# Embedding lookups, pairwise feature dot products and a three-layer top network

A Trainium2 kernel in raw Bass, and a series of changes to it. Each change is traced through the code, then its result is given.

The kernel scores 512 samples in four tiles of 128. Eight small tables are read by one-hot matmuls for the whole batch, and the other eighteen by indirect DMAs from GpSimd into `rows`, six groups a tile, which the tensor engine transposes through two `ps_cols` buffers into `cols`. For each tile the tensor engine forms every sample's Gram matrix in `ps_gram`, the vector engine rearranges it into `inter`, and the scalar engine packs the pairs for `layers`, whose fills transpose the next tile's groups. Semaphores order the engines: `group_gathered` and `group_transposed` pass the groups on, `cols_by_act`, `cols_by_dve` and `looked_up_in_cols` release `gram`, and `y_free` guards the output column. The counts rise over the whole run, so the waits in the tile loops are written in terms of the tile index or the turn.

## The inputs

The reference program's inputs, by name, type and shape:

~~~text
r_dense_features: float32 [512, 128]
ids: int32 [512, 26]
tbl_0: float32 [1250, 128]
tbl_1: float32 [12500, 128]
tbl_2: float32 [12500, 128]
tbl_3: float32 [1000, 128]
tbl_4: float32 [1250, 128]
tbl_5: float32 [1250, 128]
tbl_6: float32 [1250, 128]
tbl_7: float32 [1250, 128]
tbl_8: float32 [125000, 128]
tbl_9: float32 [12500, 128]
tbl_10: float32 [1250, 128]
tbl_11: float32 [1250, 128]
tbl_12: float32 [12500, 128]
tbl_13: float32 [1250, 128]
tbl_14: float32 [12500, 128]
tbl_15: float32 [1000, 128]
tbl_16: float32 [1000, 128]
tbl_17: float32 [12500, 128]
tbl_18: float32 [12500, 128]
tbl_19: float32 [1000, 128]
tbl_20: float32 [12500, 128]
tbl_21: float32 [1250, 128]
tbl_22: float32 [1000, 128]
tbl_23: float32 [1250, 128]
tbl_24: float32 [1250, 128]
tbl_25: float32 [1250, 128]
W_top1: float32 [607, 512]
b_top1: float32 [512]
W_top2: float32 [512, 256]
b_top2: float32 [256]
W_top3: float32 [256, 1]
~~~

## The kernel

This version passes the check below.

~~~python
import numpy as np
import concourse.bass as bass
from concourse import mybir
from contextlib import ExitStack
TABLE_ROWS = [1250, 12500, 12500, 1000, 1250, 1250, 1250, 1250, 125000, 12500, 1250, 1250, 12500, 1250, 12500,
              1000, 1000, 12500, 12500, 1000, 12500, 1250, 1000, 1250, 1250, 1250]
TABLES = len(TABLE_ROWS)
FEATS = TABLES + 1
DIM = 128
BATCH = 512
ROWS = 128
TILES = BATCH // ROWS
H1, H2 = 512, 256
PAIRS = FEATS * (FEATS - 1) // 2
LOOKED_UP = [3, 15, 16, 19, 22, 0, 4, 5]
GATHERED = [n for n in range(TABLES) if n not in LOOKED_UP]
NL, NGA = len(LOOKED_UP), len(GATHERED)
GROUP = 4
DENSE_GROUP = 3
DENSE = NL + GROUP * DENSE_GROUP
ORDER = [n + 1 for n in LOOKED_UP + GATHERED]
ORDER.insert(DENSE, 0)
SHIFTS = FEATS // 2
CHUNKS = 3
CHUNK_F = FEATS // CHUNKS
CHUNK = CHUNK_F * SHIFTS
LP = 125
LP_MAIN = 120
def pair_rows():
    iu, ju = np.triu_indices(FEATS, k=1)
    row = {(int(a), int(b)): n for n, (a, b) in enumerate(zip(iu, ju))}
    rows = []
    for f in range(FEATS):
        for k in range(1, SHIFTS + 1):
            a, b = ORDER[f], ORDER[(f + k) % FEATS]
            rows.append(row[min(a, b), max(a, b)])
    return rows
def build(nc, dense, ids_gather, ids_lookup, tables, w_dense, w_pairs, b1, w2, b2, w3, out):
    fp32 = mybir.dt.float32
    fp32r = mybir.dt.float32r
    i32 = mybir.dt.int32
    ALU = mybir.AluOpType
    ACT = mybir.ActivationFunctionType
    Q = 32
    QUADS = ROWS // Q
    FIRST = NL
    GROUPS = [list(range(g, min(g + GROUP, FEATS - 1))) for g in range(FIRST, FEATS - 1, GROUP)] + [[FEATS - 1]]
    NG = len(GROUPS)
    BY_ACT, BY_DVE = [0, 1, 4], [2, 3, 5]
    assert sorted(BY_ACT + BY_DVE) == list(range(NG)) and DENSE_GROUP in BY_DVE
    TBUF = 4
    PBUF = 3
    WARM_UP = 14
    NBUF = 3
    ACT_CHUNKS = 2
    AHEAD = 2
    WHERE_FIRST = {2: 0, 3: 1, 4: 2, 5: 3}
    WHERE = {0: 0, 1: 1, 2: 2, 3: 3, 4: 4, 5: 4}
    AFTER = [min(g + 1, NL - 2) for g in range(NG)] + [NL - 2, NL - 1]
    K1 = H1 // 128
    WRAPPED = FEATS + SHIFTS
    COUNTS = [TABLE_ROWS[n] // LP for n in LOOKED_UP]
    CMAX = max(COUNTS)
    assert all(c * LP == TABLE_ROWS[n] for c, n in zip(COUNTS, LOOKED_UP))
    ctx = ExitStack()
    with ctx:
        def sb(name, shape, dt=fp32):
            return ctx.enter_context(nc.sbuf_tensor(name, shape, dt))
        def ps(name, shape, dt=fp32):
            return ctx.enter_context(nc.psum_tensor(name, shape, dt))
        def sem(name):
            return ctx.enter_context(nc.semaphore(name))
        zeros = sb("zeros", [128, 512], mybir.dt.bfloat16)
        identity = sb("identity", [128, 128])
        row_of = {c: sb(f"row_of{c}", [LP, c]) for c in sorted(set(COUNTS))}
        ids_now = sb("ids_now", [ROWS, 2, NGA], i32)
        w_dense_2 = sb("w_dense_2", [DIM, 2, H1])
        w_dense_sum = sb("w_dense_sum", [DIM, H1])
        w_pairs_sb = sb("w_pairs_sb", [CHUNK + 1, CHUNKS, H1])
        w2_sb = sb("w2_sb", [128, K1, H2])
        b2_sb = sb("b2_sb", [ROWS, H2])
        w3_sb = sb("w3_sb", [ROWS, H2])
        ids_wide = sb("ids_wide", [LP, NL, BATCH], i32)
        table = [sb(f"table{i}", [LP, CMAX, DIM]) for i in range(TBUF)]
        table_high = [sb(f"table_high{i}", [LP, CMAX, DIM], fp32r) for i in range(PBUF)]
        table_low = [sb(f"table_low{i}", [LP, CMAX, DIM], fp32r) for i in range(PBUF)]
        one_hot = [sb(f"one_hot{i}", [LP, CMAX, BATCH], fp32r) for i in range(NBUF)]
        distance = sb("distance", [LP, ACT_CHUNKS, BATCH])
        one = sb("one", [LP, 1])
        looked_up = sb("looked_up", [DIM, NL, BATCH])
        rows = sb("rows", [ROWS, FEATS - FIRST, DIM])
        cols = sb("cols", [DIM, FEATS, ROWS])
        inter = sb("inter", [ROWS, WRAPPED * 32])
        packed = sb("packed", [ROWS, PAIRS])
        pairs = sb("pairs", [CHUNK + 1, CHUNKS, ROWS])
        h1_cols = sb("h1_cols", [128, K1, ROWS])
        h2 = sb("h2", [ROWS, H2])
        h2_w3 = sb("h2_w3", [ROWS, H2])
        y = sb("y", [ROWS, 1])
        ps_cols = [ps(f"ps_cols{i}", [DIM, GROUP, ROWS]) for i in range(2)]
        ps_gram = ps("ps_gram", [128, 2, 512])
        bank = [ps(f"bank{i}", [128, 512]) for i in range(4)]
        ps_lookup = bank[0:2]
        ps_h1 = [bank[n][:, 0:ROWS] for n in range(K1)]
        ps_pairs = [bank[K1 - 1][0:CHUNK, 0:ROWS], ps_gram[0:CHUNK, 0, 0:ROWS], ps_gram[0:CHUNK, 1, 0:ROWS]]
        ps_h2 = bank[0][:, 0:H2]
        ids_loaded = [sem(f"ids_loaded{i}") for i in range(2)]
        ids_wide_loaded = [sem(f"ids_wide_loaded{i}") for i in range(NL)]
        table_loaded = [sem(f"table_loaded{i}") for i in range(NL)]
        weights_loaded = sem("weights_loaded")
        dense_loaded = sem("dense_loaded")
        group_gathered = [sem(f"group_gathered{g}") for g in range(NG)]
        groups_begun = sem("groups_begun")
        zeros_ready = sem("zeros_ready")
        identity_zeroed = sem("identity_zeroed")
        identity_ready = sem("identity_ready")
        row_of_ready = sem("row_of_ready")
        ones_ready = sem("ones_ready")
        gram_pads_ready = sem("gram_pads_ready")
        w_dense_ready = sem("w_dense_ready")
        high_ready = sem("high_ready")
        low_ready = sem("low_ready")
        one_hot_by_dve = sem("one_hot_by_dve")
        one_hots_by_act = sem("one_hots_by_act")
        distance_ready = sem("distance_ready")
        one_ready = sem("one_ready")
        lookup_summed = sem("lookup_summed")
        lookup_copied = sem("lookup_copied")
        group_transposed = sem("group_transposed")
        cols_by_dve = sem("cols_by_dve")
        cols_by_act = sem("cols_by_act")
        looked_up_in_cols = sem("looked_up_in_cols")
        dense_multiplied = sem("dense_multiplied")
        gram_ready = sem("gram_ready")
        inter_ready = sem("inter_ready")
        packed_ready = sem("packed_ready")
        pairs_transposed = sem("pairs_transposed")
        pairs_ready = sem("pairs_ready")
        h1_summed = sem("h1_summed")
        h1_ready = sem("h1_ready")
        h2_summed = sem("h2_summed")
        h2_biased = sem("h2_biased")
        y_ready = sem("y_ready")
        y_free = sem("y_free")
        out_stored = sem("out_stored")
        inter_at = inter[:, 0:1]
        def inter_pairs(c):
            return bass.AP(inter_at.tensor, inter_at.offset + 32 + 33 * CHUNK_F * c,
                           [list(inter_at.ap[0]), [33, CHUNK_F], [32, SHIFTS]])
        block = ctx.enter_context(nc.Block())
        @block.sync
        def _(sp):
            def load_ids(t):
                sp.dma_start(ids_now[:, t % 2, :], ids_gather[t * ROWS:(t + 1) * ROWS, :])\
                  .then_inc(ids_loaded[t % 2], 16)
            def load_dense(t):
                sp.dma_start(rows[:, DENSE - FIRST, :], dense[t * ROWS:(t + 1) * ROWS, :]).then_inc(dense_loaded, 16)
            def store(t):
                sp.wait_ge(y_ready, t + 1)
                sp.dma_start(out[t * ROWS:(t + 1) * ROWS, :], y[:, :]).then_inc(out_stored, 16)
                sp.wait_ge(out_stored, 16 * (t + 1))
                sp.sem_inc(y_free, 1)
            load_ids(0)
            for i in range(NL):
                c = COUNTS[i]
                if i >= TBUF:
                    sp.wait_ge(low_ready, i - TBUF + 1)
                sp.dma_start(ids_wide[:, i, :], ids_lookup[i:i + 1, :].to_broadcast([LP, BATCH]))\
                  .then_inc(ids_wide_loaded[i], 16)
                sp.dma_start(table[i % TBUF][0:LP_MAIN, 0:c, :],
                             tables[LOOKED_UP[i]][0:c * LP_MAIN, :].rearrange("(p c) d -> p c d", c=c))\
                  .then_inc(table_loaded[i], 16)
                sp.dma_start(table[i % TBUF][LP_MAIN:LP, 0:c, :],
                             tables[LOOKED_UP[i]][c * LP_MAIN:, :].rearrange("(p c) d -> p c d", c=c))\
                  .then_inc(table_loaded[i], 16)
                if i == 0:
                    load_ids(1)
                    load_dense(0)
            sp.dma_start(w_dense_2[:, :, :], w_dense.rearrange("(a p) n -> p a n", a=2)).then_inc(weights_loaded, 16)
            sp.dma_start(w_pairs_sb[0:CHUNK, :, :],
                         w_pairs.rearrange("(c p) n -> p c n", c=CHUNKS)).then_inc(weights_loaded, 16)
            sp.dma_start(w_pairs_sb[CHUNK:CHUNK + 1, CHUNKS - 1, :],
                         b1.rearrange("(a n) -> a n", a=1)).then_inc(weights_loaded, 16)
            sp.dma_start(w2_sb[:, :, :], w2.rearrange("(c p) n -> p c n", c=K1)).then_inc(weights_loaded, 16)
            sp.dma_start(b2_sb[:, :], b2.rearrange("(a n) -> a n", a=1).to_broadcast([ROWS, H2]))\
              .then_inc(weights_loaded, 16)
            sp.dma_start(w3_sb[:, :], w3.rearrange("n a -> a n").to_broadcast([ROWS, H2]))\
              .then_inc(weights_loaded, 16)
            sp.sem_inc(y_free, 1)
            for t in range(TILES):
                if t + 2 < TILES:
                    sp.wait_ge(group_transposed, NG + NG * (t + 1))
                    load_ids(t + 2)
                if t + 1 < TILES:
                    sp.wait_ge(group_transposed, NG + NG * t + DENSE_GROUP + 1)
                    load_dense(t + 1)
                if t > 0:
                    store(t - 1)
            store(TILES - 1)
        @block.gpsimd
        def _(pool):
            nc.gpsimd.memset(identity[:, :], 0.0).then_inc(identity_zeroed, 1)
            pool.wait_ge(identity_zeroed, 1)
            nc.gpsimd.affine_select(out=identity[:, :], in_=identity[:, :], compare_op=ALU.not_equal, fill=1.0,
                                    base=0, pattern=[[-1, 128]], channel_multiplier=1).then_inc(identity_ready, 1)
            for c, t in row_of.items():
                nc.gpsimd.iota(t[:, :], pattern=[[1, c]], base=0, channel_multiplier=c,
                               allow_small_or_imprecise_dtypes=True).then_inc(row_of_ready, 1)
            with pool.Fori(0, TILES // 2) as turn:
                for half in range(2):
                    t = turn * 2 + half
                    pool.wait_ge(ids_loaded[half], 16 * (turn + 1))
                    pool.sem_inc(groups_begun, 1)
                    for g, feats in enumerate(GROUPS):
                        pool.wait_ge(group_transposed, NG * t + g + 1)
                        pool.sem_inc(groups_begun, 1)
                        for f in feats:
                            if f == DENSE:
                                continue
                            n = f - FIRST - (f > DENSE)
                            nc.gpsimd.indirect_dma_start(
                                out=rows[:, f - FIRST, :], out_offset=None, in_=tables[GATHERED[n]][:, :],
                                in_offset=bass.IndirectOffsetOnAxis(ap=ids_now[:, half, n:n + 1], axis=0),
                            ).then_inc(group_gathered[g], 16)
        @block.tensor
        def _(pe):
            def keep_warm(n):
                for _ in range(n):
                    nc.tensor.matmul(bank[K1 - 1][:, :], zeros[:, 0:128], zeros[:, :], start=True, stop=True)
            def look_up(i):
                pe.wait_ge(high_ready, i + 1)
                pe.wait_ge(low_ready, i + 1)
                if i >= 2:
                    pe.wait_ge(lookup_copied, i - 1)
                for c in range(COUNTS[i]):
                    if c < COUNTS[i] - ACT_CHUNKS:
                        pe.wait_ge(one_hot_by_dve, sum(COUNTS[:i]) - i * ACT_CHUNKS + c + 1)
                    else:
                        pe.wait_ge(one_hots_by_act, i + 1)
                    for part in (table_high, table_low):
                        last = nc.tensor.matmul(ps_lookup[i % 2][:, :], part[i % PBUF][:, c, :], one_hot[i % NBUF][:, c, :],
                                                start=c == 0 and part is table_high,
                                                stop=c == COUNTS[i] - 1 and part is table_low)
                last.then_inc(lookup_summed, 1)
            def transpose_group(g, t):
                feats = GROUPS[g]
                if g == DENSE_GROUP:
                    pe.wait_ge(dense_loaded, 16 * (t + 1))
                    pe.wait_ge(group_gathered[g], 16 * (len(feats) - 1) * (t + 1))
                else:
                    pe.wait_ge(group_gathered[g], 16 * len(feats) * (t + 1))
                if g >= 2 or not isinstance(t, int) or t > 0:
                    before, tile = (g - 2, t) if g >= 2 else (max(x for x in range(NG) if x % 2 == g), t - 1)
                    copied, groups = (cols_by_act, BY_ACT) if before in BY_ACT else (cols_by_dve, BY_DVE)
                    pe.wait_ge(copied, len(groups) * tile + groups.index(before) + 1)
                for i, f in enumerate(feats):
                    last = nc.tensor.transpose(ps_cols[g % 2][:, i, :], rows[:, f - FIRST, :], identity[:, :])
                last.then_inc(group_transposed, 1)
            def gram(t):
                pe.wait_ge(cols_by_dve, len(BY_DVE) * (t + 1))
                pe.wait_ge(cols_by_act, len(BY_ACT) * (t + 1))
                pe.wait_ge(looked_up_in_cols, t + 2)
                for q in range(Q):
                    at = q % (Q // 2) * FEATS
                    for j in range(QUADS):
                        p = Q * j + q
                        last = nc.tensor.matmul(ps_gram[32 * j:32 * j + FEATS, q // (Q // 2), at:at + FEATS],
                                                cols[:, :, p], cols[:, :, p], start=True, stop=True,
                                                tile_position=(0, 32 * j))
                last.then_inc(gram_ready, 1)
            def layers(t, fill):
                def transpose_pairs(c):
                    pe.wait_ge(packed_ready, CHUNKS * t + c + 1)
                    nc.tensor.transpose(ps_pairs[c], packed[:, CHUNK * c:CHUNK * (c + 1)],
                                        identity[:, :]).then_inc(pairs_transposed, 1)
                def layer1_dense(n):
                    return nc.tensor.matmul(ps_h1[n], w_dense_sum[:, 128 * n:128 * (n + 1)], cols[:, DENSE, :],
                                            start=True, stop=False)
                def layer1(c, n):
                    k = CHUNK + (c == CHUNKS - 1)
                    return nc.tensor.matmul(ps_h1[n], w_pairs_sb[0:k, c, 128 * n:128 * (n + 1)], pairs[0:k, c, :],
                                            start=False, stop=c == CHUNKS - 1)
                pe.wait_ge(h2_biased, t + 1)
                for n in range(K1 - 1):
                    layer1_dense(n)
                fill(0)
                transpose_pairs(0)
                fill(1)
                pe.wait_ge(pairs_ready, CHUNKS * t + 1)
                layer1_dense(K1 - 1).then_inc(dense_multiplied, 1)
                for n in range(K1):
                    layer1(0, n)
                    if n == 0:
                        transpose_pairs(1)
                        transpose_pairs(2)
                for c in range(1, CHUNKS):
                    pe.wait_ge(pairs_ready, CHUNKS * t + c + 1)
                    for n in range(K1):
                        last = layer1(c, n)
                        if c == CHUNKS - 1:
                            last.then_inc(h1_summed, 1)
                    if c == 1:
                        fill(2)
                fill(3)
                for n in range(K1):
                    pe.wait_ge(h1_ready, K1 * t + n + 1)
                    last = nc.tensor.matmul(ps_h2, h1_cols[:, n, :], w2_sb[:, n, :], start=n == 0, stop=n == K1 - 1)
                last.then_inc(h2_summed, 1)
                fill(4)
            pe.wait_ge(zeros_ready, 1)
            keep_warm(WARM_UP)
            pe.wait_ge(identity_ready, 1)
            pe.sem_inc(group_transposed, NG)
            for n in range(NL):
                look_up(n)
                for k in range(NG + AHEAD):
                    if AFTER[k] == n:
                        transpose_group(k % NG, k // NG)
            pe.wait_ge(gram_pads_ready, 1)
            pe.wait_ge(w_dense_ready, 1)
            pe.wait_ge(lookup_copied, NL)
            def transpose_at(n, t, where):
                for g in where:
                    if where[g] == n:
                        transpose_group(g, t + 1)
                        if n == 4:
                            keep_warm(2)
                if n == 0:
                    keep_warm(3)
            gram(0)
            layers(0, lambda n: transpose_at(n, 0, WHERE_FIRST))
            with pe.Fori(1, TILES - 1) as t:
                gram(t)
                layers(t, lambda n: transpose_at(n, t, WHERE))
            gram(TILES - 1)
            layers(TILES - 1, lambda n: keep_warm(3) if n == 0 else None)
        @block.scalar
        def _(act):
            def copy_group(g, t):
                act.wait_ge(group_transposed, NG * (t + 1) + g + 1)
                nc.scalar.activation(cols[:, GROUPS[g][0]:GROUPS[g][-1] + 1, :],
                                     ps_cols[g % 2][:, 0:len(GROUPS[g]), :], ACT.Copy).then_inc(cols_by_act, 1)
            def copy_lookup(i):
                act.wait_ge(lookup_summed, i + 1)
                nc.scalar.activation(looked_up[:, i, :], ps_lookup[i % 2][:, :], ACT.Copy).then_inc(lookup_copied, 1)
            def measure_distance(i):
                first = COUNTS[i] - ACT_CHUNKS
                act.wait_ge(ids_wide_loaded[i], 16)
                if i == 0:
                    act.wait_ge(row_of_ready, len(row_of))
                else:
                    act.wait_ge(one_hots_by_act, i)
                for n in range(ACT_CHUNKS):
                    nc.scalar.activation(distance[:, n, :], ids_wide[:, i, :], ACT.Square, scale=-1.0,
                                         bias=row_of[COUNTS[i]][:, first + n:first + n + 1])\
                      .then_inc(distance_ready, 1)
            def one_hots_by_distance(i):
                if i == 0:
                    act.wait_ge(one_ready, 1)
                if i >= NBUF:
                    act.wait_ge(lookup_summed, i - NBUF + 1)
                act.wait_ge(distance_ready, (i + 1) * ACT_CHUNKS)
                nc.scalar.activation(one_hot[i % NBUF][:, COUNTS[i] - ACT_CHUNKS:COUNTS[i], :], distance[:, :, :],
                                     ACT.Relu, scale=-1.0, bias=one[:, :]).then_inc(one_hots_by_act, 1)
            def place_first(i, n):
                nc.scalar.activation(cols[:, i:i + n, :], looked_up[:, i:i + n, 0:ROWS], ACT.Copy)\
                  .then_inc(looked_up_in_cols, 1)
            def place_looked_up(t):
                at = t * ROWS
                src = looked_up[:, :, bass.ds(at, ROWS)] if not isinstance(t, int) else looked_up[:, :, at:at + ROWS]
                nc.scalar.activation(cols[:, 0:NL, :], src, ACT.Copy).then_inc(looked_up_in_cols, 1)
            def layers(t, fill):
                def pack(c):
                    act.wait_ge(inter_ready, 2 * t + (1 if c == 0 else 2))
                    nc.scalar.activation(packed[:, CHUNK * c:CHUNK * (c + 1)].rearrange("p (f k) -> p f k", k=SHIFTS),
                                         inter_pairs(c), ACT.Copy).then_inc(packed_ready, 1)
                def copy_pairs(c):
                    act.wait_ge(pairs_transposed, CHUNKS * t + c + 1)
                    nc.scalar.activation(pairs[0:CHUNK, c, :], ps_pairs[c], ACT.Copy).then_inc(pairs_ready, 1)
                pack(0)
                fill(0)
                copy_pairs(0)
                pack(1)
                pack(2)
                fill(1)
                copy_pairs(1)
                copy_pairs(2)
                fill(2)
                for n in range(K1):
                    act.wait_ge(h1_summed, K1 * t + n + 1)
                    nc.scalar.activation(h1_cols[:, n, :], ps_h1[n], ACT.Relu).then_inc(h1_ready, 1)
                fill(3)
                fill(4)
            for n in range(NL + 2):
                if n < NL:
                    measure_distance(n)
                    act.wait_ge(table_loaded[n], 32)
                    if n >= PBUF:
                        act.wait_ge(lookup_summed, n - PBUF + 1)
                    nc.scalar.activation(table_high[n % PBUF][:, 0:COUNTS[n], :], table[n % TBUF][:, 0:COUNTS[n], :],
                                         ACT.Copy).then_inc(high_ready, 1)
                if n >= 2:
                    for g in BY_ACT:
                        if AFTER[g] == n - 2:
                            copy_group(g, 0)
                    if n - 2 == NL - 1:
                        act.wait_ge(lookup_copied, NL - 1)
                        place_first(0, NL - 1)
                    copy_lookup(n - 2)
                if n < NL:
                    one_hots_by_distance(n)
            act.wait_ge(lookup_copied, NL)
            place_first(NL - 1, 1)
            act.wait_ge(ones_ready, 1)
            def fill(n, t, where):
                if n == 2:
                    place_looked_up(t + 1)
                for g in BY_ACT:
                    if where.get(g) == n:
                        copy_group(g, t + 1)
            act.wait_ge(gram_ready, 1)
            for g in range(AHEAD):
                copy_group(g, 1)
            layers(0, lambda n: fill(n, 0, WHERE_FIRST))
            with act.Fori(1, TILES - 1) as t:
                layers(t, lambda n: fill(n, t, WHERE))
            layers(TILES - 1, lambda n: None)
        @block.vector
        def _(dve):
            def copy_group(g, t):
                dve.wait_ge(group_transposed, NG * (t + 1) + g + 1)
                nc.vector.tensor_copy(cols[:, GROUPS[g][0]:GROUPS[g][-1] + 1, :],
                                      ps_cols[g % 2][:, 0:len(GROUPS[g]), :]).then_inc(cols_by_dve, 1)
            def prepare_lookup(i):
                c = COUNTS[i]
                dve.wait_ge(ids_wide_loaded[i], 16)
                if i >= NBUF:
                    dve.wait_ge(lookup_summed, i - NBUF + 1)
                for n in range(c - ACT_CHUNKS):
                    nc.vector.tensor_scalar(one_hot[i % NBUF][:, n, :], ids_wide[:, i, :], row_of[c][:, n:n + 1], None,
                                            ALU.is_equal).then_inc(one_hot_by_dve, 1)
                    if n == c - ACT_CHUNKS - 1:
                        dve.wait_ge(high_ready, i + 1)
                        nc.vector.tensor_tensor(table_low[i % PBUF][:, 0:c, :], table[i % TBUF][:, 0:c, :],
                                                table_high[i % PBUF][:, 0:c, :].bitcast(fp32), ALU.subtract)\
                          .then_inc(low_ready, 1)
            def to_pairs(t):
                dve.wait_ge(gram_ready, t + 1)
                grams = ps_gram[:, :, 0:Q // 2 * FEATS].rearrange("p h (q m) -> p m h q", m=FEATS)
                for m, at in ((FEATS, 0), (SHIFTS, FEATS)):
                    nc.vector.transpose(inter[:, 32 * at:32 * (at + m)].rearrange("p (m h f) -> p m h f", h=2, f=Q // 2),
                                        grams[:, 0:m, :, :]).then_inc(inter_ready, 1)
            def finish(t):
                dve.wait_ge(h2_summed, t + 1)
                nc.vector.tensor_tensor(h2[:, :], ps_h2, b2_sb[:, :], ALU.add).then_inc(h2_biased, 1)
                dve.wait_ge(h2_biased, t + 2)
                dve.wait_ge(y_free, t + 1)
                nc.vector.scalar_tensor_tensor(out=h2_w3[:, :], in0=h2[:, :], scalar=0.0, in1=w3_sb[:, :],
                                               op0=ALU.max, op1=ALU.mult, accum_out=y[:, :]).then_inc(y_ready, 1)
            dve.sem_inc(h2_biased, 1)
            nc.vector.memset(zeros[:, :], 0.0).then_inc(zeros_ready, 1)
            nc.vector.memset(one[:, :], 1.0).then_inc(one_ready, 1)
            nc.vector.memset(ps_gram[:, :, :], 0.0).then_inc(gram_pads_ready, 1)
            nc.vector.memset(pairs[:, :, :], 1.0).then_inc(ones_ready, 1)
            dve.wait_ge(row_of_ready, len(row_of))
            for n in range(NL + 2):
                if n < NL:
                    prepare_lookup(n)
                for g in BY_DVE:
                    if AFTER[g] == n - 2:
                        copy_group(g, 0)
            dve.wait_ge(weights_loaded, 6 * 16)
            nc.vector.tensor_tensor(w_dense_sum[:, :], w_dense_2[:, 0, :], w_dense_2[:, 1, :], ALU.add)\
              .then_inc(w_dense_ready, 1)
            def tile(t, where):
                to_pairs(t)
                for n in range(5):
                    if n == 4:
                        finish(t)
                    for g in BY_DVE:
                        if where[g] == n:
                            if g == DENSE_GROUP:
                                dve.wait_ge(dense_multiplied, t + 1)
                            copy_group(g, t + 1)
            tile(0, WHERE_FIRST)
            with dve.Fori(1, TILES - 1) as t:
                tile(t, WHERE)
            to_pairs(TILES - 1)
            finish(TILES - 1)
def kernel(**inputs):
    import concourse.bacc as bacc
    from concourse.bass_utils import run_bass_kernel_spmd
    nc = bacc.Bacc("TRN2", target_bir_lowering=False, num_devices=1)
    w1 = np.asarray(inputs["W_top1"])
    ids = np.asarray(inputs["ids"])
    laid_out = {
        "dense": inputs["r_dense_features"],
        "ids_gather": ids[:, GATHERED],
        "ids_lookup": ids[:, LOOKED_UP].T,
        **{f"tbl_{n}": inputs[f"tbl_{n}"] for n in range(TABLES)},
        "w_dense": np.concatenate([w1[:DIM], w1[DIM + PAIRS:]], axis=0),
        "w_pairs": w1[DIM:DIM + PAIRS][pair_rows()],
        "b1": inputs["b_top1"], "w2": inputs["W_top2"], "b2": inputs["b_top2"], "w3": inputs["W_top3"],
    }
    arrays, aps = {}, {}
    for name, a in laid_out.items():
        a = np.ascontiguousarray(a)
        arrays[f"in_{name}"] = a
        aps[name] = nc.dram_tensor(f"in_{name}", a.shape, mybir.dt.from_np(a.dtype), kind="ExternalInput").ap()
    out = nc.dram_tensor("out_y", (BATCH, 1), mybir.dt.float32, kind="ExternalOutput").ap()
    build(nc, aps["dense"], aps["ids_gather"], aps["ids_lookup"], [aps[f"tbl_{n}"] for n in range(TABLES)],
          aps["w_dense"], aps["w_pairs"], aps["b1"], aps["w2"], aps["b2"], aps["w3"], out)
    r = run_bass_kernel_spmd(nc, [arrays], core_ids=[0])
    return r.results[0]["out_y"]
~~~

## The check

Each version is built for the chip and then run in the instruction-level simulator with its race detector on. The run must end, and the outputs must be finite and agree with the reference within bounds. A version can fail by a data race (a PSUM bank conflict among them), a semaphore race, a deadlock, NaN or inf, wrong values, a read of memory that it has not written, or a refusal by the build. The simulator fills memory that was never written with NaN and refuses most reads of bytes that still belong to an earlier tile.

## Change 1, to the kernel above

~~~diff
--- before.py
+++ after.py
@@ -174,8 +174,7 @@
                              tables[LOOKED_UP[i]][c * LP_MAIN:, :].rearrange("(p c) d -> p c d", c=c))\
                   .then_inc(table_loaded[i], 16)
                 if i == 0:
-                    load_ids(1)
-                    load_dense(0)
+                    sp.dma_start(rows[:, DENSE - FIRST, :], dense[0:ROWS, :]).then_inc(dense_loaded, 16)
             sp.dma_start(w_dense_2[:, :, :], w_dense.rearrange("(a p) n -> p a n", a=2)).then_inc(weights_loaded, 16)
             sp.dma_start(w_pairs_sb[0:CHUNK, :, :],
                          w_pairs.rearrange("(c p) n -> p c n", c=CHUNKS)).then_inc(weights_loaded, 16)
~~~

The early `load_ids(1)` is removed from the table loop, and the `load_dense(0)` beside it is written out as a direct DMA. Two things are to be checked: whether `ids_loaded[1]` reaches 16, with tile 1's ids in `ids_now`, without needing a transpose that itself waits for those ids, and whether `dense_loaded` still counts 16 for each tile's load into `rows`.

`ids_loaded[1]` is raised only by `load_ids` of an odd tile. With the early call gone, the one such call left is `load_ids(3)`, in the sync loop at `t = 1`, behind `sp.wait_ge(group_transposed, NG + NG * (t + 1))`, which asks for 18. The tensor engine gives 6 at the start and 6 for tile 0, so 18 means that all of tile 1's groups are transposed.

After tile 0, GpSimd waits for `ids_loaded[1]` at 16 and issues no gather of tile 1. After `look_up(6)` the tensor engine calls `transpose_group(0, 1)`, which needs `group_gathered[0]` at 128, and tile 0 gave 64. So `group_transposed` stays at 12: the tensor engine waits for GpSimd, GpSimd for sync, and sync for the tensor engine. No line loads tile 1's ids either.

The direct DMA copies `dense[0:ROWS, :]` into the slot that `load_dense(0)` used and adds 16, so the `dense_loaded` counts are unchanged. The circle over the ids stops the kernel.

Verdict: it deadlocks.

Result: the version deadlocked.

~~~text
DeadlockException: Deadlock detected!
simulate(): machine quiescent with 10 timeline(s) still parked — deadlock:
  Core 0: PE waits for PL, PL waits for SP, SP waits for PE.
  The program has branches, so an instruction said to be still to come may never run.
  Core 0: PE is stuck at I-552 (EventSemaphore, just before kernel.py:256): group_gathered0 (Sem120) is 64 and must be >= 128. PL I-145 (DMACopy, kernel.py:220) adds 16 on each pass of its loop, and PL is stuck in that loop at I-218; 7 more instructions would add to it.
  Core 0: PL is stuck at I-218 (EventSemaphore, just after kernel.py:220): ids_loaded1 (Sem101) is 0 and must be >= 16. SP I-94 (DMACopy, kernel.py:154) would add 16, but SP is stuck at it.
[cut]
~~~

## Change 2, to the kernel above

~~~diff
--- before.py
+++ after.py
@@ -73,6 +73,7 @@
         zeros = sb("zeros", [128, 512], mybir.dt.bfloat16)
         identity = sb("identity", [128, 128])
         row_of = {c: sb(f"row_of{c}", [LP, c]) for c in sorted(set(COUNTS))}
+        ids_all = sb("ids_all", [ROWS, TILES * NGA], i32)
         ids_now = sb("ids_now", [ROWS, 2, NGA], i32)
         w_dense_2 = sb("w_dense_2", [DIM, 2, H1])
         w_dense_sum = sb("w_dense_sum", [DIM, H1])
@@ -104,7 +105,8 @@
         ps_h1 = [bank[n][:, 0:ROWS] for n in range(K1)]
         ps_pairs = [bank[K1 - 1][0:CHUNK, 0:ROWS], ps_gram[0:CHUNK, 0, 0:ROWS], ps_gram[0:CHUNK, 1, 0:ROWS]]
         ps_h2 = bank[0][:, 0:H2]
-        ids_loaded = [sem(f"ids_loaded{i}") for i in range(2)]
+        ids_loaded = sem("ids_loaded")
+        ids_copied = sem("ids_copied")
         ids_wide_loaded = [sem(f"ids_wide_loaded{i}") for i in range(NL)]
         table_loaded = [sem(f"table_loaded{i}") for i in range(NL)]
         weights_loaded = sem("weights_loaded")
@@ -150,17 +152,7 @@
         block = ctx.enter_context(nc.Block())
         @block.sync
         def _(sp):
-            def load_ids(t):
-                sp.dma_start(ids_now[:, t % 2, :], ids_gather[t * ROWS:(t + 1) * ROWS, :])\
-                  .then_inc(ids_loaded[t % 2], 16)
-            def load_dense(t):
-                sp.dma_start(rows[:, DENSE - FIRST, :], dense[t * ROWS:(t + 1) * ROWS, :]).then_inc(dense_loaded, 16)
-            def store(t):
-                sp.wait_ge(y_ready, t + 1)
-                sp.dma_start(out[t * ROWS:(t + 1) * ROWS, :], y[:, :]).then_inc(out_stored, 16)
-                sp.wait_ge(out_stored, 16 * (t + 1))
-                sp.sem_inc(y_free, 1)
-            load_ids(0)
+            sp.dma_start(ids_all[:, :], ids_gather).then_inc(ids_loaded, 16)
             for i in range(NL):
                 c = COUNTS[i]
                 if i >= TBUF:
@@ -174,8 +166,7 @@
                              tables[LOOKED_UP[i]][c * LP_MAIN:, :].rearrange("(p c) d -> p c d", c=c))\
                   .then_inc(table_loaded[i], 16)
                 if i == 0:
-                    load_ids(1)
-                    load_dense(0)
+                    sp.dma_start(rows[:, DENSE - FIRST, :], dense[0:ROWS, :]).then_inc(dense_loaded, 16)
             sp.dma_start(w_dense_2[:, :, :], w_dense.rearrange("(a p) n -> p a n", a=2)).then_inc(weights_loaded, 16)
             sp.dma_start(w_pairs_sb[0:CHUNK, :, :],
                          w_pairs.rearrange("(c p) n -> p c n", c=CHUNKS)).then_inc(weights_loaded, 16)
@@ -187,16 +178,20 @@
             sp.dma_start(w3_sb[:, :], w3.rearrange("n a -> a n").to_broadcast([ROWS, H2]))\
               .then_inc(weights_loaded, 16)
             sp.sem_inc(y_free, 1)
-            for t in range(TILES):
-                if t + 2 < TILES:
-                    sp.wait_ge(group_transposed, NG + NG * (t + 1))
-                    load_ids(t + 2)
-                if t + 1 < TILES:
-                    sp.wait_ge(group_transposed, NG + NG * t + DENSE_GROUP + 1)
-                    load_dense(t + 1)
-                if t > 0:
-                    store(t - 1)
-            store(TILES - 1)
+            sp.wait_ge(group_transposed, NG + DENSE_GROUP + 1)
+            sp.dma_start(rows[:, DENSE - FIRST, :], dense[ROWS:2 * ROWS, :]).then_inc(dense_loaded, 16)
+            with sp.Fori(0, TILES - 2) as t:
+                sp.wait_ge(group_transposed, NG * (t + 2) + DENSE_GROUP + 1)
+                sp.dma_start(rows[:, DENSE - FIRST, :], dense[bass.ds((t + 2) * ROWS, ROWS), :]).then_inc(dense_loaded, 16)
+                sp.wait_ge(y_ready, t + 1)
+                sp.dma_start(out[bass.ds(t * ROWS, ROWS), :], y[:, :]).then_inc(out_stored, 16)
+                sp.wait_ge(out_stored, 16 * (t + 1))
+                sp.sem_inc(y_free, 1)
+            for t in (TILES - 2, TILES - 1):
+                sp.wait_ge(y_ready, t + 1)
+                sp.dma_start(out[t * ROWS:(t + 1) * ROWS, :], y[:, :]).then_inc(out_stored, 16)
+                sp.wait_ge(out_stored, 16 * (t + 1))
+                sp.sem_inc(y_free, 1)
         @block.gpsimd
         def _(pool):
             nc.gpsimd.memset(identity[:, :], 0.0).then_inc(identity_zeroed, 1)
@@ -206,10 +201,13 @@
             for c, t in row_of.items():
                 nc.gpsimd.iota(t[:, :], pattern=[[1, c]], base=0, channel_multiplier=c,
                                allow_small_or_imprecise_dtypes=True).then_inc(row_of_ready, 1)
+            pool.wait_ge(ids_loaded, 16)
             with pool.Fori(0, TILES // 2) as turn:
                 for half in range(2):
                     t = turn * 2 + half
-                    pool.wait_ge(ids_loaded[half], 16 * (turn + 1))
+                    nc.gpsimd.tensor_copy(ids_now[:, half, :], ids_all[:, bass.ds(t * NGA, NGA)])\
+                      .then_inc(ids_copied, 1)
+                    pool.wait_ge(ids_copied, t + 1)
                     pool.sem_inc(groups_begun, 1)
                     for g, feats in enumerate(GROUPS):
                         pool.wait_ge(group_transposed, NG * t + g + 1)
@@ -377,12 +375,12 @@
                 def copy_pairs(c):
                     act.wait_ge(pairs_transposed, CHUNKS * t + c + 1)
                     nc.scalar.activation(pairs[0:CHUNK, c, :], ps_pairs[c], ACT.Copy).then_inc(pairs_ready, 1)
+                fill(0)
                 pack(0)
-                fill(0)
                 copy_pairs(0)
+                fill(1)
                 pack(1)
                 pack(2)
-                fill(1)
                 copy_pairs(1)
                 copy_pairs(2)
                 fill(2)
@@ -495,7 +493,7 @@
     ids = np.asarray(inputs["ids"])
     laid_out = {
         "dense": inputs["r_dense_features"],
-        "ids_gather": ids[:, GATHERED],
+        "ids_gather": ids[:, GATHERED].reshape(TILES, ROWS, NGA).transpose(1, 0, 2).reshape(ROWS, TILES * NGA),
         "ids_lookup": ids[:, LOOKED_UP].T,
         **{f"tbl_{n}": inputs[f"tbl_{n}"] for n in range(TABLES)},
         "w_dense": np.concatenate([w1[:DIM], w1[DIM + PAIRS:]], axis=0),
~~~

All gather ids are loaded once into `ids_all` and copied per tile into `ids_now` by GpSimd, the sync engine's tile loop becomes a `Fori`, and on the scalar engine `fill(0)` moves ahead of `pack(0)` and `fill(1)` ahead of `pack(1)`. Two things are to be checked: whether each moved `copy_group` waits only for transposes that need no later `pack`, and whether each `ids_now` half is overwritten only after its gathers finish.

`WHERE_FIRST` puts no group of `BY_ACT` at 0 or 1. With `WHERE`, `fill(0)` is `copy_group(0, t + 1)` and `fill(1)` is `copy_group(1, t + 1)`. The tensor engine issues the first transpose before `transpose_pairs(0)` and the second right after it, before its wait on `pairs_ready`. So the first needs no pack of this tile, and the second needs only `pack(0)`, which precedes `fill(1)`. Both follow `gram(t)` on the tensor engine. By the Trainium skill's page "TensorE: Matmul & The Clock Gate", matmuls complete in program order, so neither copy overwrites `cols` while `gram(t)` reads it.

Tiles 0 and 2 share one half of `ids_now`, tiles 1 and 3 the other. Before tile 2's `tensor_copy`, GpSimd has passed tile 1's last wait, `group_transposed` at 12; before tile 3's, 18. With 6 given at the start, these counts cover every group of tile 0 and of tile 1, and each transpose waited for its full `group_gathered` count. The gathers have finished, and `ids_copied` at `t + 1` orders the new ones after the copy. The sync engine keeps the removed loop's order of dense loads and stores, with the same wait directly before each.

Verdict: it passes the check.

Result: the version passed the check.

## Change 3, on top of change 2

~~~diff
--- before.py
+++ after.py
@@ -201,7 +201,6 @@
             for c, t in row_of.items():
                 nc.gpsimd.iota(t[:, :], pattern=[[1, c]], base=0, channel_multiplier=c,
                                allow_small_or_imprecise_dtypes=True).then_inc(row_of_ready, 1)
-            pool.wait_ge(ids_loaded, 16)
             with pool.Fori(0, TILES // 2) as turn:
                 for half in range(2):
                     t = turn * 2 + half
~~~

The GpSimd wait for `ids_loaded` to reach 16 before the tile loop is removed. Two things are to be checked: whether some remaining wait orders the first `tensor_copy` from `ids_all` after the DMA that fills it, and whether the wait on `ids_copied` ensures that the indirect gathers read loaded ids from `ids_now`.

`ids_all` has one writer, the sync engine's DMA, which adds 16 to `ids_loaded`. In the version it starts from, the removed line is the only wait on that semaphore. What remains on GpSimd before the first `tensor_copy` is a `memset` and the wait on its own `identity_zeroed`, then `affine_select` and two `iota` instructions of 8 and 10 columns. The waits on `group_transposed` come after the copy in the loop, and they count the tensor engine's work in any case.

So nothing places the copy after the load. The Trainium skill's page "DMA: Bandwidth & Descriptors" gives a DMA a fixed cost of about 2 µs, while GpSimd has only these few short instructions to run first. The copy reads `ids_all` while its bytes have never been written.

`ids_copied` is raised by that same copy. `pool.wait_ge(ids_copied, t + 1)` orders the gathers after the copy and says nothing of the load, so they would use whatever was moved as row numbers. The read of `ids_all` comes first and is refused there.

Verdict: it reads memory that it has not written, or goes out of bounds.

Result: the version read memory that it had not written, or went out of bounds.

~~~text
RuntimeError: Attempt to read data for sbuf tensor ids_all (id: 10) accessed memory that's uninitialized
~~~

## Change 4, on top of change 2

~~~diff
--- before.py
+++ after.py
@@ -493,7 +493,7 @@
     ids = np.asarray(inputs["ids"])
     laid_out = {
         "dense": inputs["r_dense_features"],
-        "ids_gather": ids[:, GATHERED].reshape(TILES, ROWS, NGA).transpose(1, 0, 2).reshape(ROWS, TILES * NGA),
+        "ids_gather": ids[:, GATHERED],
         "ids_lookup": ids[:, LOOKED_UP].T,
         **{f"tbl_{n}": inputs[f"tbl_{n}"] for n in range(TABLES)},
         "w_dense": np.concatenate([w1[:DIM], w1[DIM + PAIRS:]], axis=0),
~~~

The host now passes `ids_gather` as the plain `ids[:, GATHERED]` array, without the regrouping by tile. Two things are to be checked: whether the DMA's source shape agrees with that of `ids_all`, and whether columns `t * NGA` onward of partition `p` in `ids_all` hold the ids of sample `t * ROWS + p`.

The source is now `[512, 18]` and `ids_all` is `[128, 72]`. Both hold 9216 elements. The Trainium skill's page "DMA: Bandwidth & Descriptors" treats the two sides of a DMA as separate access patterns, each with its own dims, so the elements run in row-major order on both sides and the transfer fills the tile completely.

Partition `p` receives flat elements `72 * p` to `72 * p + 71`, which are rows `4 * p` to `4 * p + 3` of the source. Columns from `t * NGA` therefore hold the ids of sample `4 * p + t`, while tile `t` needs those of sample `128 * t + p`. The two agree only where `3 * p = 127 * t`: at `p = 0, t = 0` and at `p = 127, t = 3`.

Column `n` within each block of 18 is still the id for `GATHERED[n]`, so every index is valid for its table and all numbers are finite. But 510 of the 512 samples combine their own dense row and eight looked-up rows with eighteen rows of another sample, and `out` is wrong.

Verdict: it gives wrong values.

Result: the version gave wrong values.

~~~text
output 0 (512, 1): relative error 3.067e-01 (under 2e-2 is asked for); farthest at (373, 0): -0.09582411497831345 for 0.2576485276222229
~~~
